# A change to a kernel

A Trainium2 kernel in raw Bass. Each change is traced through the code before it is run; then its result is given, and at the end why.

## The inputs

From the reference program:

~~~python
kernel_name = 'mk_vit_tower_cls_d1_tok_img1024_r4_1972a4'
~~~

The reference program's inputs, by name, type and shape:

~~~text
x: float32 [32, 64, 256, 4]
cls_tok: float32 [1, 1, 256]
L0_tok_Wq_w: float32 [64, 64]
L0_tok_Wq_b: float32 [64]
L0_tok_Wk_w: float32 [64, 64]
L0_tok_Wk_b: float32 [64]
L0_tok_Wv_w: float32 [64, 64]
L0_tok_Wv_b: float32 [64]
L0_tok_w_bias: float32 [256, 256]
L0_tok_out_w: float32 [256, 256]
L0_tok_out_b: float32 [256]
L0_tok_ln_g: float32 [256]
L0_tok_ln_b: float32 [256]
L0_tok_local_mask: bool [256, 256]
L0_attn_Wq: float32 [256, 256]
L0_attn_Wkv: float32 [256, 1280]
L0_attn_Wout: float32 [1024, 256]
L0_ffn_g1: float32 [256]
L0_ffn_Wq: float32 [256, 256]
L0_ffn_Wdkv: float32 [256, 128]
L0_ffn_Wuk: float32 [128, 256]
L0_ffn_Wuv: float32 [128, 256]
L0_ffn_Wo: float32 [256, 256]
L0_ffn_g2: float32 [256]
L0_ffn_gate_w: float32 [256, 8]
L0_ffn_w1: float32 [8, 256, 512]
L0_ffn_w2: float32 [8, 512, 256]
~~~

## The kernel

This version passes the check below. Parts that the changes do not touch are left out, as marked.

~~~python
from contextlib import ExitStack
import numpy as np
import concourse.bass as bass
from concourse import mybir
class Names:
    pass
F32 = mybir.dt.float32
F32R = mybir.dt.float32r
BF16 = mybir.dt.bfloat16
U8 = mybir.dt.uint8
I32 = mybir.dt.int32
U32 = mybir.dt.uint32
# ... lines 13 to 15 left out
P = 128
F, L, H = 64, 256, 4
MODEL = F * H
KT = MODEL // P
LT = L // P
SEQ = L + 1
HEADS, DK, DV = 16, 16, 64
# ... lines 23 to 31 left out
LN_EPS, RMS_EPS, L2_EPS = 1e-5, 1e-6, 1e-12
# ... lines 33 to 37 left out
def sbuf(nc, ctx, name, shape, dt=F32):
    return ctx.enter_context(nc.sbuf_tensor(name, shape, dt))
# ... lines 40 to 42 left out
def sems(nc, ctx, *names):
    held = [nc.alloc_semaphore(n) for n in names]
    ctx.callback(release, nc, held)
    return held
# ... lines 47 to 51 left out
def load_constants(nc, v, a):
    with ExitStack() as ctx:
# ... lines 54 to 69 left out
        sq = sbuf(nc, ctx, "c_sq", [1, 1536])
# ... lines 71 to 82 left out
        ps = ctx.enter_context(nc.psum_tensor("ps0", [P, 8, 512], F32))
        (zeroed, tables, ld_bd, ld_w, ld_mask, ld_bias, ld_cls, all_rows, mask_f, wb_ready, wbT, bias_split,
         cls_stats, cls_norm, cls_T, cls_Tc, cls_proj, cls_sq, cls_ss, cls_rn, cls_unit, cls_vb, cls_mul, cls_sum,
         cls_pair, cls_step, cls_v, identr, cls_lift, cls_rstd, powers, wv_high, ew_done) = sems(
# ... lines 87 to 92 left out
        def _(sp):
# ... lines 94 to 104 left out
            for n, b in enumerate((a.bk, a.bk, a.bv, a.bv, a.bk, a.bk, a.bv, a.bv)):
# ... lines 106 to 133 left out
        def _(pool):
            pool.memset(v.inv_root[:], -0.5).then_inc(powers, 1)
            pool.memset(v.root[:], 0.5).then_inc(powers, 1)
            pool.memset(v.ident[:], 0.0).then_inc(zeroed, 1)
# ... lines 138 to 150 left out
            pool.affine_select(out=v.ident[:], in_=v.ident[:], compare_op=ALU.not_equal, fill=1.0, base=0,
# ... lines 152 to 168 left out
            pool.tensor_copy(v.sel8[:].rearrange("p (g h) -> p g h", h=2),
                             v.ident[:].rearrange("p (g r) -> p g r", r=32)[:, :, 0:2])
            pool.tensor_copy(v.ident_bf[:], v.ident[:]).then_inc(identr, 1)
# ... lines 172 to 185 left out
        def _(act):
            act.wait_ge(ld_cls, 160)
            for k in range(KT):
                for h in range(2):
                    for e in range(2):
                        act.activation(v.wqk[:, k].rearrange("p (a h r e g) -> p h e a g r", a=4, h=2, e=2, g=2)[:, h, e],
                                       wqk0[:, k].rearrange("p (a g h e r) -> p h e a g r", a=4, h=2, e=2, g=2)[:, h, e],
                                       ACT.Copy)
            act.wait_ge(cls_proj, 1)
            act.activation(sq[:, 0:512], ps[0:1, 3, :], ACT.Square).then_inc(cls_sq, 1)
            act.activation(sq[:, 512:1536], ps[0:1, 4:6, :].rearrange("p a n -> p (a n)"),
# ... lines 197 to 201 left out
        def _(dve):
# ... lines 203 to 236 left out
            dve.tensor_reduce(ss[:, 0:32], sq[:, 0:512].rearrange("p (g d) -> p g d", d=DK), AX.X,
                              ALU.add).then_inc(cls_ss, 1)
            dve.tensor_reduce(ss[:, 32:48], sq[:, 512:1536].rearrange("p (g d) -> p g d", d=DV), AX.X,
                              ALU.add).then_inc(cls_ss, 1)
            dve.wait_ge(cls_ss, 2)
            dve.tensor_scalar(ss[:], ss[:], L2_EPS ** 2, None, ALU.max).then_inc(cls_lift, 1)
# ... lines 243 to 269 left out
            dve.wait_ge(cls_mul, 6)
            dve.tensor_reduce(sums[:], qkw[:].rearrange("p w (h d) -> p w h d", d=DK), AX.X, ALU.add).then_inc(cls_sum, 1)
            halves = v.ident[:].rearrange("p (h b d) -> p b h d", h=4, b=2)
# ... lines 273 to 279 stand in the diff
                return x.rearrange("p (c q e) -> p c e q", c=2, q=4)
            for k in range(KT):
                for r in range(3):
# ... lines 283 to 301 left out
        def _(pe):
            pe.wait_ge(tables, 1)
            pe.wait_ge(cls_norm, 1)
            for k in range(KT):
                last = pe.transpose(ps[:, 2, k:k + 1], cn[:, k * P:(k + 1) * P], v.ident[0:1, 0:1])
# ... lines 307 to 316 left out
            for s in range(LT):
                for t in range(LT):
                    last = pe.transpose(ps[:, s, t * P:(t + 1) * P], wb[:, t, s * P:(s + 1) * P], v.ident[:])
# ... lines 320 to 327 left out
def mixer_and_attention(nc, v, a, nb):
    with ExitStack() as ctx:
# ... lines 330 to 352 left out
        qsq = sbuf(nc, ctx, "qsq", [P, KT, L])
        ksq = sbuf(nc, ctx, "ksq", [P, KT, L])
        qm = sbuf(nc, ctx, "qm", [P, LT, HEADS])
        rq = sbuf(nc, ctx, "rq", [P, 2, LT, HEADS])
        km = sbuf(nc, ctx, "km", [P, LT, HEADS])
# ... lines 358 to 369 left out
        R = sbuf(nc, ctx, "R", [P, 2, 2, LT, L])
        PR = sbuf(nc, ctx, "PR", [P, 2, 2, LT, QCOLS])
# ... lines 372 to 377 stand in the diff
        orr = sbuf(nc, ctx, "orr", [P, LT, HEADS])
        onm = sbuf(nc, ctx, "onm", [P, LT, HEADS])
# ... lines 380 to 386 left out
        ps = ctx.enter_context(nc.psum_tensor("psA", [P, 8, 512], F32))
        (x_loaded, x2_ready, q_done, kv_done, eq_done, ek_done, ev_done, den_done, den_t, den_r, num_done, y_done,
         hpre_done, ln_stats, ln_rooted, ln_done, h1_done, ln2_stats, ln2_rooted, xn_done, xn_T, xT_done, xh_done,
         xl_done) = sems(
            nc, ctx, "x_loaded", "x2_ready", "q_done", "kv_done", "eq_done", "ek_done", "ev_done", "den_done", "den_t",
# ... lines 392 to 405 stand in the diff
            nc, ctx, "o_low", "o_lift", "o_rooted", "o_norms", "o_tanh", "o_scale", "sc_turned", "sc_hi", "sc_split",
            "sc_spread", "oT_done", "out_done", "h2_done", "h2_stored", "h1_kept", "pool_step")
        block = ctx.enter_context(nc.Block())
        x_flat = a.x.rearrange("n c l h -> n c (l h)")
# ... lines 410 to 416 stand in the diff
                eng.wait_ge(sem, n)
        def samples(eng, body, last_body):
# ... lines 419 to 425 left out
        def _(sp):
# ... lines 427 to 433 left out
            def keep_parts(tiles, rows, out):
                for n, part in enumerate(tiles):
# ... lines 436 to 438 left out
            def lay_out_keys(c, moved):
                for hh in range(2):
                    for at in (0, 32):
                        to = 64 * hh + at
                        sp.dma_start(ks[to:to + 32, 4 * c:4 * c + 4].bitcast(F32).rearrange("p m n -> p (m n)"),
                                     v.kparts[c, hh].rearrange("a (r m) n -> (a r) (m n)", m=4)).then_inc(moved, 16)
            def lay_out_queries(c, moved):
                for hh in range(2):
                    for at, n in ((0, 0), (32, 1)):
                        to = 64 * hh + at
# ... lines 449 to 451 left out
            def spread_heads(j, c):
                if c == 0:
                    sp.wait_ge(kl_done, j + 1)
                    keep_parts((kh, kl), v.kparts, k_out)
                    sp.wait_ge(ql_done, j + 1)
                    keep_parts((qh, ql, qh), v.qparts, q_out)
                    sp.wait_ge(k_out, 64 * j + 64)
                    lay_out_keys(0, moved0)
                    sp.wait_ge(q_out, 96 * j + 96)
                    lay_out_queries(0, moved0)
                else:
                    need(sp, sim_done, PAIRS * j)
                    lay_out_keys(1, moved1)
                    lay_out_queries(1, moved1)
# ... lines 466 to 476 left out
            with sp.Fori(1, nb - 3) as i:
                done, at, now = sp.snap(i - 1), sp.snap(i + 3), sp.snap(i + 1)
# ... lines 479 to 481 left out
                load_x(at)
# ... lines 483 to 495 left out
        def _(pool):
# ... lines 497 to 501 left out
            def keep_h1(i, d):
                need(pool, h2_done, i)
# ... lines 504 to 506 left out
            def class_parts(j, e):
                pool.wait_ge(prl_done, j + 1)
                need(pool, av_done, PAIRS * (j - 1))
                pool.tensor_tensor(psq[:], prl[:], prl[:], ALU.mult).then_inc(p_sq, 1)
                pool.wait_ge(p_sq, j + 1)
                pool.sem_inc(pool_step, 1)
                pool.tensor_copy(v.pcl[:, e, 0:L], psq[:]).then_inc(p_hi, 1)
                pool.wait_ge(racl_done, j + 1)
                pool.tensor_tensor(acl[:, e], racl[:], racl[:], ALU.mult).then_inc(acl_done, 1)
                pool.wait_ge(p_hi, j + 1)
                pool.wait_ge(acl_done, j + 1)
                pool.tensor_tensor(v.pcl[64:CROWS, e, 0:L], psq[64:CROWS], v.pcl[64:CROWS, e, 0:L].bitcast(F32),
                                   ALU.subtract).then_inc(p_ready, 1)
                pool.wait_ge(p_ready, j + 1)
# ... lines 521 to 549 left out
            pool.memset(qs[F:P, 0].bitcast(F32), 0.0).then_inc(other_rows, 1)
            pool.memset(qs[0:F, 1].bitcast(F32), 0.0).then_inc(other_rows, 1)
            pool.wait_ge(other_rows, 2)
# ... lines 553 to 555 left out
        def _(act):
# ... lines 557 to 564 left out
            def tokens_turned(j):
                act.wait_ge(xn_T, j + 1)
                act.activation(xT[:], ps[:, BXT, :].rearrange("p (k n) -> p k n", k=KT), ACT.Copy).then_inc(xT_done, 1)
                act.activation(xh[:], ps[:, BXT, :].rearrange("p (k n) -> p k n", k=KT), ACT.Copy).then_inc(xh_done, 1)
            def keys(j):
                act.wait_ge(kT_done, j + 1)
# ... lines 571 to 576 stand in the diff
                act.activation(racl[:], ps[:, BCLS, CLS:CLS + 32].rearrange("p (t g) -> p t g", t=LT),
                               ACT.Relu).then_inc(racl_done, 1)
            def values(j, n):
                t, half, bank = VPIECES[n]
                act.wait_ge(v_done, 4 * j + n + 1)
                act.activation(Vr[:, t, half * 512:(half + 1) * 512], ps[:, bank, :], ACT.Copy)
# ... lines 583 to 585 left out
            def queries(j):
                act.wait_ge(qT_done, j + 1)
                act.activation(qh[:], ps[:, BQT, :].rearrange("p (c n) -> p c n", c=KT), ACT.Copy)
                act.activation(qsq[:], ps[:, BQT, :].rearrange("p (c n) -> p c n", c=KT), ACT.Square).then_inc(q_sq, 1)
            def relu(i, p):
                act.wait_ge(sim_done, PAIRS * i + p + 1)
                need(act, prob_done, PAIRS * i + p - 1)
                act.activation(R[:, p % 2].rearrange("p a t n -> p t a n"),
                               ps[:, 0:2, :].rearrange("p t (a n) -> p t a n", a=2), ACT.Relu).then_inc(relu_done, 1)
            def take_outputs(i, d, p):
                act.wait_ge(av_done, PAIRS * i + p + 1)
                act.activation(oTs[:, d, p], ps[:, 2 + p % 2, 0:QCOLS], ACT.Copy).then_inc(o_copied, 1)
                act.activation(osq[:, p], ps[:, 2 + p % 2, 0:L], ACT.Square).then_inc(o_sq, 1)
            def sums_out(i, b):
                act.wait_ge(o_sums, 2 * i + b + 1)
                act.activation(osums[:], ps[:, SBANK[b], 0:L], ACT.Copy).then_inc(sums_copied, 1)
# ... lines 602 to 604 left out
            def front(j):
                mixer(j)
                tokens_turned(j)
                keys(j)
# ... lines 609 to 614 stand in the diff
            def sample(i, d, before, more):
                j = i + 1
                if before:
# ... lines 618 to 638 left out
                    keys(j)
                    queries(j)
                    values(j, 0)
# ... lines 642 to 647 stand in the diff
                    values(j, 2)
                    values(j, 3)
                    class_sims(j)
# ... lines 651 to 658 left out
        def _(dve):
# ... lines 660 to 668 left out
            def tokens(j):
                dve.wait_ge(x_loaded, 32 * j + 32)
                need(dve, hpre_done, j)
# ... lines 672 to 699 left out
            def first_norm(j, e):
                dve.wait_ge(ln_rooted, j + 1)
                dve.wait_ge(ln_done, LT * j + LT)
                need(dve, h1_kept, j - 1)
# ... lines 704 to 707 left out
                layer_norm_stats(j, [h1[:, e, t] for t in range(LT)], stats2, mv2, rstd2, ln2_stats)
            def second_norm(j, e):
                dve.wait_ge(ln2_rooted, j + 1)
# ... lines 711 to 719 stand in the diff
                dve.reciprocal(rk[:], km[:]).then_inc(k_inv, 1)
            def token_lows(j):
                dve.wait_ge(xh_done, j + 1)
                dve.tensor_tensor(xl[:], xT[:], xh[:].bitcast(F32), ALU.subtract).then_inc(xl_done, 1)
            def key_lows(j):
                dve.wait_ge(k_sq, j + 1)
                dve.tensor_tensor(kl[:], ps[:, BKT, :].rearrange("p (c n) -> p c n", c=KT), kh[:].bitcast(F32),
                                  ALU.subtract).then_inc(kl_done, 1)
            def query_lows(j):
                dve.wait_ge(q_sq, j + 1)
                dve.tensor_tensor(ql[:], ps[:, BQT, :].rearrange("p (c n) -> p c n", c=KT), qh[:].bitcast(F32),
                                  ALU.subtract).then_inc(ql_done, 1)
# ... lines 732 to 736 left out
            def value_lift(j, t):
                dve.wait_ge(v_ss, 4 * j + 2 * t + 2)
                dve.tensor_scalar(vsm[:, t], vss[:, t], L2_EPS ** 2, None, ALU.max).then_inc(v_lift, 1)
            def value_rows(j, e, t):
                dve.wait_ge(v_c, 2 * j + t + 1)
                dve.tensor_tensor(V[:, e, t].rearrange("p (g d) -> p g d", d=DV),
# ... lines 743 to 750 stand in the diff
            def prob(i, d, p):
                dve.wait_ge(relu_done, PAIRS * i + p + 1)
                need(dve, av_done, PAIRS * i + p - 1)
                dve.wait_ge(acl_done, i + 1)
# ... lines 755 to 757 left out
            def keep_sums(i, d, b):
                dve.wait_ge(o_ss, 2 * i + b + 1)
                dve.tensor_copy(ssb[:, d, :, 8 * b:8 * b + 8],
                                ps[:, SBANK[b], SUMS:SUMS + 16].rearrange("p (t h) -> p t h", t=LT)).then_inc(ss_done, 1)
            def output_norms(i, d):
                dve.wait_ge(ss_done, 2 * i + 2)
                dve.wait_ge(q_inv, i + 1)
# ... lines 765 to 771 left out
            def output_scale(i, d):
                dve.wait_ge(o_rooted, i + 1)
                dve.tensor_tensor(onm[:], oss[:, 1], orr[:], ALU.mult).then_inc(o_norms, 1)
                dve.tensor_scalar(orn[:], orr[:], 1 / L2_EPS, None, ALU.min).then_inc(o_norms, 1)
# ... lines 776 to 799 left out
            def front(j, e):
# ... lines 801 to 812 left out
                key_lows(j)
                query_lows(j)
                value_sums(j, 0)
# ... lines 816 to 826 stand in the diff
                prob(i, d, 0)
                if before:
                    keep_sums(i - 1, 1 - d, 1)
# ... lines 830 to 876 left out
                    value_sums(j, 1)
                    value_lift(j, 0)
# ... lines 879 to 890 stand in the diff
                output_norms(i, d)
                output_scale(i, d)
# ... lines 893 to 904 left out
        def _(pe):
            def mixer_queries(j):
                pe.wait_ge(x2_ready, j + 1)
                need(pe, v_sq, 4 * j)
                need(pe, q_lift, j)
                for hp in range(2):
# ... lines 911 to 916 stand in the diff
                    last = pe.matmul(ps[:, BK0 + t, hp * 256:hp * 256 + 256], x2[:, hp, t * P:(t + 1) * P],
                                     v.wkv_bd[:], start=False, stop=True, skip_group_check=True)
# ... lines 919 to 929 left out
            def mix_values(j):
                pe.wait_ge(ev_done, LT * j + LT)
                need(pe, ss_done, 2 * (j - 1))
                mix(j, BNUM, 1, num_done)
            def residual(j):
                pe.wait_ge(ev_done, LT * j + 1)
                for t in range(LT):
                    pe.matmul(ps[:, BPRE, t * MODEL:(t + 1) * MODEL], v.ones_bf[0:96, :], v.biasr[0:96, 512:768],
                              start=t == 0, stop=False, skip_group_check=True)
                for t in range(LT):
                    for hp in range(2):
                        pe.matmul(ps[:, BPRE, t * MODEL + hp * P:t * MODEL + hp * P + P], x2[:, hp, t * P:(t + 1) * P],
                                  v.ident[:], start=False, stop=False, skip_group_check=True)
            def mixer_output(j):
                pe.wait_ge(y_done, j + 1)
                for t in range(LT):
                    for hp in range(2):
                        last = pe.matmul(ps[:, BPRE, t * MODEL:(t + 1) * MODEL], yT[:, hp, t * P:(t + 1) * P],
                                         v.outw[:, hp, :], start=False, stop=True, skip_group_check=True)
                last.then_inc(hpre_done, 1)
            def turn_tokens(j):
                pe.wait_ge(xn_done, LT * j + LT)
                for k in range(KT):
                    for t in range(LT):
                        last = pe.transpose(ps[:, BXT, k * L + t * P:k * L + (t + 1) * P],
                                            xn[:, t, k * P:(k + 1) * P], v.ident[:])
# ... lines 956 to 965 left out
            def project_queries(j):
                need(pe, ss_done, 2 * j - 1)
                project(BQT, 0, qT_done)
            def project_values(j, n):
                t, half, bank = VPIECES[n]
                if n == 0:
                    pe.wait_ge(xh_done, j + 1)
                    need(pe, h2_done, j - 1)
                elif n == 1:
                    pe.wait_ge(kl_done, j + 1)
                elif n == 2:
                    pe.wait_ge(ql_done, j + 1)
# ... lines 978 to 984 left out
                    pe.wait_ge(xl_done, j + 1)
                for k in range(KT):
# ... lines 987 to 1004 stand in the diff
                for t in range(LT):
                    for k in range(KT):
# ... lines 1007 to 1016 stand in the diff
                    pe.wait_ge(moved0, 128 * i + 128)
                elif p == 4:
                    pe.wait_ge(moved1, 128 * i + 128)
                need(pe, relu_done, PAIRS * i + p)
                for t in range(LT):
                    last = pe.matmul(ps[:, t, :].rearrange("p (a n) -> p a n", a=2), ks[:, p, t * P:(t + 1) * P],
                                     qs[:, :, p, :], start=True, stop=True, skip_group_check=True)
                last.then_inc(sim_done, 1)
            def attend(i, d, p):
                if p == 0:
                    pe.wait_ge(p_ready, i + 1)
                    pe.wait_ge(v_ready, 2 * i + 2)
                need(pe, o_sq, PAIRS * i + p - 1)
                pe.wait_ge(prob_done, PAIRS * i + p + 1)
                pe.matmul(ps[:, 2 + p % 2, 0:QCOLS], v.vcls3[:, p * P:(p + 1) * P], v.pcl[:, d, :], start=True,
                          stop=False, skip_group_check=True)
                for t in range(LT):
                    for hh in range(2):
                        n = 2 * p + hh
                        last = pe.matmul(ps[64 * hh:64 * hh + 64, 2 + p % 2, 0:QCOLS], V[:, d, t, n * DV:(n + 1) * DV],
                                         PR[:, p % 2, hh, t, :], start=False, stop=True, skip_group_check=True)
                last.then_inc(av_done, 1)
            def head_sums(i, b):
                pe.wait_ge(o_sq, PAIRS * i + 4 * b + 4)
                if b == 0:
                    need(pe, oT_done, 4 * i)
                for g in range(4):
                    last = pe.matmul(ps[32 * g:32 * g + 32, SBANK[b], 0:L], v.half2[:], osq[:, 4 * b + g, :], start=True,
                                     stop=True, skip_group_check=True)
                last.then_inc(o_sums, 1)
            def turn_sums(i, b):
                pe.wait_ge(sums_copied, 2 * i + b + 1)
                for t in range(LT):
                    last = pe.matmul(ps[:, SBANK[b], SUMS + 8 * t:SUMS + 8 * t + 8], osums[:, t * P:(t + 1) * P], v.sel8[:],
                                     start=True, stop=True, skip_group_check=True)
                last.then_inc(o_ss, 1)
            def turn_scale(i, more):
# ... lines 1054 to 1056 left out
                for t in range(LT):
                    last = pe.transpose(ps[:, BSC, t * P:(t + 1) * P], osc[:, t, :], v.ident[:])
                last.then_inc(sc_turned, 1)
            def spread_scale(i, m, more):
# ... lines 1061 to 1066 left out
                for p in (2 * m, 2 * m + 1):
                    bank = 5 + 2 * (m % 2)
                    pe.matmul(ps[:, bank, p % 2 * L:(p % 2 + 1) * L], v.ind80[:, p * P:(p + 1) * P], scs[:], start=True,
                              stop=True, skip_group_check=True).then_inc(sc_spread, 1)
            def project_outputs(i, m):
                pe.wait_ge(oT_done, 4 * i + m + 1)
                for p in (2 * m, 2 * m + 1):
                    for t in range(LT):
                        last = pe.matmul(ps[:, BOUT, t * MODEL:(t + 1) * MODEL], OT[:, m % 2, p % 2, t * P:(t + 1) * P],
                                         v.wout[:, p, :], start=p == 0 and t == 0, stop=p == PAIRS - 1,
                                         skip_group_check=True)
                last.then_inc(out_done, 1)
            def front(j):
# ... lines 1080 to 1085 left out
                mixer_output(j)
                turn_tokens(j)
                project_keys(j)
# ... lines 1089 to 1099 stand in the diff
                if more:
                    mixer_queries(j)
                if before:
# ... lines 1103 to 1145 left out
                    project_keys(j)
                    project_queries(j)
                    project_values(j, 0)
# ... lines 1149 to 1164 stand in the diff
                turn_sums(i, 1)
                turn_scale(i, False)
                spread_scale(i, 0, False)
# ... lines 1168 to 1176 left out
def class_tokens(nc, v, a, nb):
    NP = PAIRS * nb
    NT = NP // P
    with ExitStack() as ctx:
        sq = sbuf(nc, ctx, "b_sq", [P, NP])
# ... lines 1182 to 1203 left out
        ps = ctx.enter_context(nc.psum_tensor("psB", [P, 8, 512], F32))
        (squared, norms_sum, norms, tanhed, scaled, unit, attn_out, h2_done, stat, y_done, ysq_done, rms, hn_done,
         hn_T, hT_done, c_done, cT_done, kv_done, v_copied, k_copied, vT_done, v_turned, spread, sc_turned,
         o_done, x_done, stored, lifted, rooted, x_clear, tables, ld_gate) = sems(
# ... lines 1208 to 1224 left out
        def _(pool):
            pool.memset(v.xcls[:], 0.0).then_inc(x_clear, 1)
            pool.wait_ge(lifted, 2)
            power(pool, nrm[:], ssum[:], v.root).then_inc(norms, 1)
            power(pool, rnm[:], ssm[:], v.inv_root).then_inc(norms, 1)
# ... lines 1230 to 1246 left out
        def _(act):
            act.activation(sq[:], oc, ACT.Square).then_inc(squared, 1)
            act.wait_ge(norms, 1)
# ... lines 1250 to 1253 left out
        def _(dve):
            dve.wait_ge(norms_sum, 1)
            dve.tensor_copy(ssum[:], ps[:, 0, 0:2 * NT].rearrange("p (c h) -> p c h", h=2)).then_inc(lifted, 1)
            dve.tensor_scalar(ssm[:], ps[:, 0, 0:2 * NT].rearrange("p (c h) -> p c h", h=2), L2_EPS ** 2, None, ALU.max).then_inc(lifted, 1)
            dve.wait_ge(tanhed, 1)
            dve.wait_ge(norms, 2)
# ... lines 1260 to 1299 left out
        def _(pe):
            pe.wait_ge(squared, 1)
            for c in range(NT):
                last = pe.matmul(ps[:, 0, 2 * c:2 * c + 2], sq[:, c * P:(c + 1) * P], v.half2[:, 0:2], start=True, stop=True,
                                 skip_group_check=True)
            last.then_inc(norms_sum, 1)
            pe.wait_ge(spread, 1)
            for c in range(NT):
                last = pe.transpose(ps[:, 7, c * P:(c + 1) * P], scx[:, c].rearrange("p h d -> p (h d)"), v.ident[:])
# ... lines 1309 to 1315 left out
            for k in range(KT):
                last = pe.transpose(ps[:, 2, k * nb:(k + 1) * nb], hn[:, k * P:(k + 1) * P], v.ident[0:nb, 0:nb])
# ... lines 1318 to 1323 left out
            for c in range(2):
                pe.matmul(ps[:, 6, c * nb:(c + 1) * nb], v.wukp[:, c * P:(c + 1) * P], cT[:], start=True, stop=True,
                          skip_group_check=True)
            pe.matmul(ps[0:nb, 4, 0:MODEL], cT[:], v.wuv[:], start=True, stop=True).then_inc(kv_done, 1)
            pe.wait_ge(v_copied, 1)
            for k in range(KT):
                last = pe.transpose(ps[:, 5, k * nb:(k + 1) * nb], vrow[:, k * P:(k + 1) * P], v.ident[0:nb, 0:nb])
# ... lines 1331 to 1335 left out
def latent_attention(nc, v, a, nb):
    with ExitStack() as ctx:
# ... lines 1338 to 1383 left out
        both = sbuf(nc, ctx, "r_both", [P, LT, NEXP], BF16)
# ... lines 1385 to 1392 left out
        ps = ctx.enter_context(nc.psum_tensor("psC", [P, 8, 512], F32))
        w_loaded, idle_row, idle_clear = sems(nc, ctx, "m_w_loaded", "m_idle_row", "m_idle_clear")
        (pad_done, preset, h2_loaded, vl_done, stored, ln_stats, rooted, y_done, kept, hn_done, hn_T, hT_done, lat_done,
         cT_done, k_done, k_copied, v_done, v_copied, q_done, q_copied, kcls_done, pool_step) = sems(
# ... lines 1397 to 1399 left out
        (s_done, max_done, nm_done, qx_done, t_done, own_done, own_exp, exp_done, vl_ready, pv_done, o_copied, back_done,
         rec_done, on_done, on_turned, oT_done, wo_done, x_done, base_done, add_done, ow_done) = sems(
# ... lines 1402 to 1404 left out
        (x_sq, rms, r_rooted, z_done, z_copied, z_turned, zT_done, lg_done, lg_read, rank_step, ranked, chosen, eb_done,
         ex_done, counted, placed, slot_step, gate_step, slots, rows_out) = sems(
# ... lines 1407 to 1412 left out
        def need(eng, sem, n):
            if not isinstance(n, int) or n > 0:
                eng.wait_ge(sem, n)
# ... lines 1416 to 1428 left out
        def _(sp):
            def load_h2(j, d, loaded):
                need(sp, h2_loaded, loaded)
# ... lines 1432 to 1437 left out
            def sample(i, d, before, behind):
                at = (i, i + 2, i - 1, 2 * i + 2, 16 * i + 32)
                if not isinstance(i, int):
                    at = [sp.snap(n) for n in at]
                now, two, back, kept_at, h2_at = at
# ... lines 1443 to 1484 left out
        def _(pool):
# ... lines 1486 to 1488 left out
            def keep(j, d):
                need(pool, base_done, j - 1)
# ... lines 1491 to 1557 left out
        def _(act):
            def copy_turned(j):
                act.wait_ge(hn_T, j + 1)
                act.activation(hT[:], ps[:, BA, :].rearrange("p (k n) -> p k n", k=KT), ACT.Copy).then_inc(hT_done, 1)
            def copy_latent(j):
                act.wait_ge(lat_done, j + 1)
                act.activation(cT[:, 1:SEQ], ps[:, BA, 0:L], ACT.Copy).then_inc(cT_done, 1)
# ... lines 1565 to 1570 left out
            def copy_queries(j, d, c):
                act.wait_ge(q_done, 2 * j + c + 1)
                for b in range(2):
                    act.activation(qT[:, d, 2 * c + b, :], ps[:, (BA, BB)[c], 0:L], ACT.Copy,
                                   scale=v.half[:, b:b + 1]).then_inc(q_copied, 1)
            def copy_values(j, d):
                act.wait_ge(v_done, j + 1)
                act.activation(V[:, d, :, :, 0:DK], ps[:, BA, :].rearrange("p (t h d) -> p t h d", t=LT, d=DK),
                               ACT.Copy).then_inc(v_copied, 1)
            def copy_output(i, g):
                act.wait_ge(pv_done, 4 * i + g + 1)
                act.activation(oa[:, g % 2, :], ps[:, OB + g % 2, 0:L], ACT.Copy).then_inc(o_copied, 1)
            def copy_turned_output(i):
                act.wait_ge(on_turned, i + 1)
                act.activation(oT[:], ps[:, BB, :].rearrange("p (k n) -> p k n", k=KT), ACT.Copy).then_inc(oT_done, 1)
# ... lines 1586 to 1592 left out
            def token_squares(i, rows):
                need(act, x_done, i)
                need(act, rms, i)
                for t in range(LT):
                    act.activation(rsq[:, t], rows[:, t], ACT.Square, accum_out=ms[:, 0, t:t + 1]).then_inc(x_sq, 1)
            def copy_turned_tokens(i):
                act.wait_ge(z_turned, i)
                need(act, lg_done, LT * i - LT)
                act.activation(zT[:], ps[:, BA, :].rearrange("p (k n) -> p k n", k=KT), ACT.Copy).then_inc(zT_done, 1)
# ... lines 1602 to 1856 left out
        def _(pe):
# ... lines 1858 to 1884 left out
            def last_values(j):
                pe.wait_ge(cT_done, j + 1)
                pe.matmul(ps[:, OB + 1, L:2 * L], cT[:, SEQ - P:SEQ], v.wuv[:],
                          start=True, stop=True, skip_group_check=True).then_inc(vl_done, 1)
# ... lines 1889 to 1917 left out
            def counts(i):
# ... lines 1919 to 1922 left out
                for t in range(LT):
                    for later in range(t + 1, LT + 1):
                        c = FREE + later * NEXP
                        last = pe.matmul(ps[:, CNB, c:c + NEXP], v.ones_bf[:], both[:, t], start=False, stop=True,
                                         skip_group_check=True)
# ... lines 1928 to 1946 left out
            def turn_maxima(i, g):
                n = 4 * i + g
                need(pe, o_copied, n - 1)
                for t in (1, 0):
                    pe.wait_ge(max_done, LT * n + LT - t)
                    last = pe.transpose(ps[:, OB + g % 2, L + t * P:L + (t + 1) * P],
                                        nm[:, g % 2, t].rearrange("p h r -> p (h r)"), v.ident[:])
                last.then_inc(nm_done, 1)
            def mask_keys(i, g, first=None):
# ... lines 1956 to 1958 left out
                for h in range(4):
                    pe.matmul(ps[:, h, :].rearrange("p (a n) -> p a n", a=2)[:, :, 0:P + 1], v.ident_bf[:], v.causal_k[:],
                              start=True, stop=False, skip_group_check=True)
            def lowered_scores(i, d, g):
                pe.wait_ge(qx_done, 4 * i + g + 1)
                for t in range(LT):
                    for h in range(4):
                        rows = slice(32 * h, 32 * h + 32)
                        last = pe.matmul(ps[:, h, t * L:L + t * (P + 1)], kT[rows, d, g, t * P:(t + 1) * P],
                                         qx[rows, g % 2, t * (P - 1):L], start=False, stop=True, skip_group_check=True)
                        if t and h % 2:
                            last.then_inc(t_done, 1)
            def weigh(i, d, g, more=False):
# ... lines 1972 to 1977 left out
                for t in range(LT):
                    for h in range(4):
                        last = pe.matmul(ps[32 * h:32 * h + 32, OB + g % 2, t * (P - 1):L], V[:, d, t, 4 * g + h, :],
                                         PT[:, g % 2, h, t * L:L + t * (P + 1)], start=t == 0, stop=t == LT - 1,
                                         skip_group_check=True)
                last.then_inc(pv_done, 1)
            def turn_back(i, c):
# ... lines 1985 to 1987 left out
                else:
                    pe.wait_ge(k_copied, min(2 * i + 4, 2 * nb))
                    need(pe, zT_done, i)
                for g in range(2):
                    for t in range(LT):
                        last = pe.transpose(ps[:, (BA, BB)[c], g * L + t * P:g * L + (t + 1) * P],
                                            oa[:, g, t * P:(t + 1) * P], v.ident[:])
                last.then_inc(back_done, 1)
            def turn_output(i):
                pe.wait_ge(on_done, 4 * i + 4)
                for k in range(KT):
                    for t in range(LT):
                        last = pe.transpose(ps[:, BB, k * L + t * P:k * L + (t + 1) * P], on[:, t, k * P:(k + 1) * P],
                                            v.ident[:])
                last.then_inc(on_turned, 1)
            def output(i, t):
                pe.wait_ge(oT_done, i + 1)
                for k in range(KT):
                    last = pe.matmul(ps[:, BB, t * MODEL:(t + 1) * MODEL], oT[:, k, t * P:(t + 1) * P], v.wo[:, k, :],
                                     start=k == 0, stop=k == KT - 1, skip_group_check=True)
# ... lines 2008 to 2076 left out
def load_experts(nc, v, a):
    with ExitStack() as ctx:
# ... lines 2079 to 2092 left out
        after, pairs_before = (table(n_tab, dt=I32) for _ in range(2))
# ... lines 2094 to 2096 left out
        hi_done, spent_done, rows_out, out_step, misc = sems(nc, ctx, "w_hi", "w_spent", "p_rows_out", "p_out_step",
                                                             "d_misc")
        step, wait_step, tails, cleared = sems(nc, ctx, "p_step", "p_wait_step", "p_tails", "p_cleared")
# ... lines 2100 to 2118 left out
        def _(act):
            for h, _, raw, e in parts:
                act.activation(h[:, e], raw[:, e], ACT.Copy).then_inc(hi_done, 1)
        @block.gpsimd
        def _(pool):
# ... lines 2124 to 2136 left out
            for n, (d, piece) in enumerate(unsent):
# ... lines 2138 to 2198 left out
def experts(nc, v, out):
    with ExitStack() as ctx:
# ... lines 2201 to 2205 left out
        S = sbuf(nc, ctx, "e_S", [P, 2, HID])
# ... lines 2207 to 2210 left out
        ps = ctx.enter_context(nc.psum_tensor("psE", [P, 8, 512], F32))
        x_loaded = sems(nc, ctx, *[f"e_x{d}" for d in range(XD)])
        x_T, x_hi, x_lo, hid_done, silu_done, s_T, s_hi, s_lo, w2_done, y_done, y_free, y_clear, added0, added1 = sems(
# ... lines 2214 to 2262 left out
        def _(act):
            def x_high(d, n):
                act.wait_ge(x_T, n)
                act.activation(xh[:, d].rearrange("p k n -> p (k n)"), ps[:, XB + d, 0:MODEL],
                               ACT.Copy).then_inc(x_hi, 1)
# ... lines 2268 to 2270 left out
            def s_high(d, n):
                act.wait_ge(s_T, n)
                act.activation(sh[:, d].rearrange("p k n -> p (k n)"), ps[:, SB + d, :], ACT.Copy).then_inc(s_hi, 1)
# ... lines 2274 to 2313 left out
        def _(pe):
            now = [pe.alloc_register(f"expert_now{n}") for n in range(XD)]
            ahead = [pe.alloc_register(f"expert_next{n}") for n in range(XD)]
            def read_experts(regs, at):
                pe.load(regs, v.tile_e[0:1, bass.ds(at, XD)])
# ... lines 2319 to 2377 left out
def first_weights(nc, ctx, v):
# ... lines 2379 to 2382 left out
    v.wq_bd = sbuf(nc, ctx, "wq_bd", [P, P])
    v.outw = sbuf(nc, ctx, "outw", [P, 2, MODEL])
    v.g_ln = sbuf(nc, ctx, "g_ln", [P, MODEL])
# ... lines 2386 to 2392 stand in the diff
    v.wkc = sbuf(nc, ctx, "wkc", [P, KT, CROWS])
    v.wqc = sbuf(nc, ctx, "wqc", [P, KT, HEADS])
    v.vcls3 = sbuf(nc, ctx, "vcls3", [CROWS, 1024], F32R)
    v.pcl = sbuf(nc, ctx, "pcl3", [CROWS, 2, QCOLS], F32R)
def front_stages(nc, v, a, nb, held):
    with ExitStack() as ctx:
# ... lines 2399 to 2408 left out
        v.ident = sbuf(nc, ctx, "ident", [P, P])
# ... lines 2410 to 2427 left out
        v.earlier = sbuf(nc, ctx, "earlier", [P, P], BF16)
# ... lines 2429 to 2531 left out
~~~

## The check

Each version is built for the chip and then run in the instruction-level simulator with its race detector on. The run must end, and the outputs must be finite and agree with the reference within bounds. A version can fail by a data race, a semaphore race, a deadlock, NaN or inf, wrong values, a read of memory that it has not written, or a refusal by the build. The simulator fills memory that was never written with NaN and refuses most reads of bytes that still belong to an earlier tile. The race detector takes semaphore waits and drains, with what follows from them, as order. Queue order serves between TensorE's matmuls and transposes, except in the row-tile case below; on another engine it does not order a compute instruction's write after an earlier compute instruction's read, whatever the distance. It also counts as data races, when nothing orders them, two engines on one PSUM bank and 32-partition quadrant, reads included; two matmuls from different row tiles of one tiling mode into one bank and quadrant; and two Pool instructions in which different Q7 cores both read or both write the same 16 partitions, the cores being counted from each operand's start partition. A wait on an engine's compute instruction covers its earlier compute instructions. Most reads of SBUF or PSUM bytes last written under another tensor's name are refused, padding included.

## Change 1, to the kernel above

~~~diff
--- before.py
+++ after.py
@@ -273,7 +273,10 @@
             dve.tensor_reduce(v.half[:], halves, AX.XY, ALU.add)
             for b in range(2):
                 dve.tensor_reduce(v.onerow[:, b:b + 1], halves[:, 1 - b, :, 0], AX.X, ALU.add)
-            dve.tensor_reduce(v.ind8[:].rearrange("p (m h) -> p m h", h=2),
+            dve.memset(v.ind8[:, 8:32], 0.0)
+            dve.tensor_copy(v.sel32[:].rearrange("p (g m) -> p g m", g=4),
+                            v.ident[:].rearrange("p (g r) -> p g r", g=4)[:, :, 0:8])
+            dve.tensor_reduce(v.ind8[:, 0:8].rearrange("p (m h) -> p m h", h=2),
                               v.ident[:].rearrange("p (h r m) -> p m h r", h=2, m=4), AX.X, ALU.add)
             dve.wait_ge(cls_sum, 1)
             def pairs(x):
@@ -372,6 +375,7 @@
         oTs = sbuf(nc, ctx, "oTs", [P, 2, PAIRS, QCOLS])
         osq = sbuf(nc, ctx, "osq", [P, PAIRS, L])
         osums = sbuf(nc, ctx, "osums", [P, L])
+        nsums = sbuf(nc, ctx, "nsums", [P, L])
         ssb = sbuf(nc, ctx, "ssb", [P, 2, LT, HEADS])
         oss = sbuf(nc, ctx, "oss", [P, 2, LT, HEADS])
         osm = sbuf(nc, ctx, "osm", [P, LT, HEADS])
@@ -392,14 +396,14 @@
             "den_r", "num_done", "y_done", "hpre_done", "ln_stats", "ln_rooted", "ln_done", "h1_done", "ln2_stats",
             "ln2_rooted", "xn_done", "xn_T", "xT_done", "xh_done", "xl_done")
         (kT_done, k_sq, cls_done, prl_done, racl_done, k_lift, k_inv, v_done, v_sq, v_ss, v_lift, v_rn, v_c,
-         v_ready, p_sq, p_hi, p_ready, acl_done, qT_done, q_sq, qn_done, q_lift, q_inv) = sems(
+         v_ready, p_sq, p_hi, p_ready, acl_done, qT_done, q_sq, norms_turned, norms_copied, q_lift, q_inv) = sems(
             nc, ctx, "kT_done", "k_sq", "cls_done", "prl_done", "racl_done", "k_lift", "k_inv", "v_done",
             "v_sq", "v_ss", "v_lift", "v_rn", "v_c", "v_ready", "p_sq", "p_hi", "p_ready", "acl_done", "qT_done",
-            "q_sq", "qn_done", "q_lift", "q_inv")
+            "q_sq", "norms_turned", "norms_copied", "q_lift", "q_inv")
         (sim_done, relu_done, prob_done, av_done, o_copied, o_sq, o_ss, ss_done, cleared) = sems(
             nc, ctx, "sim_done", "relu_done", "prob_done", "av_done", "o_copied", "o_sq", "o_ss", "ss_done", "cleared")
-        kl_done, ql_done, k_out, q_out, moved0, moved1, o_sums, sums_copied, kn_done, other_rows = sems(
-            nc, ctx, "kl_done", "ql_done", "k_out", "q_out", "moved0", "moved1", "o_sums", "sums_copied", "kn_done",
+        kl_done, ql_done, k_out, q_out, moved0, moved1, o_sums, sums_copied, norms_summed, other_rows = sems(
+            nc, ctx, "kl_done", "ql_done", "k_out", "q_out", "moved0", "moved1", "o_sums", "sums_copied", "norms_summed",
             "other_rows")
         (o_low, o_lift, o_rooted, o_norms, o_tanh, o_scale, sc_turned, sc_hi, sc_split, sc_spread, oT_done, out_done,
          h2_done, h2_stored, h1_kept, pool_step) = sems(
@@ -410,7 +414,7 @@
         BQ, BK0, BK1, BDEN, BNUM, BPRE = 5, 6, 7, 5, 4, 6
         BXT, BKT, BQT, BCLS, BSC, BOUT = 6, 5, 7, 6, 7, 4
         VPIECES = ((0, 0, 4), (0, 1, 5), (1, 0, 7), (1, 1, 4))
-        CLS, KN, QN, SUMS = 256, 320, 352, 256
+        CLS, NORMS, SUMS = 256, 320, 256
         SBANK = (7, 4)
         def need(eng, sem, n):
             if not isinstance(n, int) or n > 0:
@@ -571,6 +575,9 @@
                 need(act, moved1, 128 * j)
                 act.activation(kh[:], ps[:, BKT, :].rearrange("p (c n) -> p c n", c=KT), ACT.Copy)
                 act.activation(ksq[:], ps[:, BKT, :].rearrange("p (c n) -> p c n", c=KT), ACT.Square).then_inc(k_sq, 1)
+            def norm_rows(j):
+                act.wait_ge(norms_summed, j + 1)
+                act.activation(nsums[:], ps[:, BCLS, 0:L], ACT.Copy).then_inc(norms_copied, 1)
             def class_sims(j):
                 act.wait_ge(cls_done, j + 1)
                 act.activation(prl[:], ps[0:CROWS, BCLS, 0:L], ACT.Relu).then_inc(prl_done, 1)
@@ -609,6 +616,7 @@
                 queries(j)
                 values(j, 0)
                 values(j, 1)
+                norm_rows(j)
                 values(j, 2)
                 values(j, 3)
                 class_sims(j)
@@ -642,6 +650,7 @@
                 relu(i, 6)
                 if more:
                     values(j, 1)
+                    norm_rows(j)
                 take_outputs(i, d, 5)
                 relu(i, 7)
                 if more:
@@ -711,9 +720,11 @@
                 for t in range(LT):
                     dve.tensor_scalar(xn[:, t], h1[:, e, t], mv2[:, t, 0:1], rstd2[:, 1, t:t + 1], ALU.subtract,
                                       ALU.mult).then_inc(xn_done, 1)
+            def norms(w):
+                return ps[:, BCLS, NORMS:NORMS + 64].rearrange("p (t w g) -> p w t g", t=LT, w=2)[:, w]
             def key_norms(j):
-                dve.wait_ge(kn_done, j + 1)
-                dve.tensor_scalar(km[:], ps[:, BCLS, KN:KN + 32].rearrange("p (t g) -> p t g", t=LT), L2_EPS ** 2, None,
+                dve.wait_ge(norms_turned, j + 1)
+                dve.tensor_scalar(km[:], norms(1), L2_EPS ** 2, None,
                                   ALU.max).then_inc(k_lift, 1)
                 dve.wait_ge(k_lift, j + 1)
                 need(dve, v_c, 2 * j)
@@ -743,8 +754,8 @@
                                   Vr[:, t].rearrange("p (g d) -> p g d", d=DV),
                                   vc[:, t].unsqueeze(2).to_broadcast([P, HEADS, DV]), ALU.mult).then_inc(v_ready, 1)
             def query_norms(j, e):
-                dve.wait_ge(qn_done, j + 1)
-                dve.tensor_scalar(qm[:], ps[:, BCLS, QN:QN + 32].rearrange("p (t g) -> p t g", t=LT), L2_EPS ** 2, None,
+                dve.wait_ge(norms_turned, j + 1)
+                dve.tensor_scalar(qm[:], norms(0), L2_EPS ** 2, None,
                                   ALU.max).then_inc(q_lift, 1)
                 dve.wait_ge(q_lift, j + 1)
                 dve.reciprocal(rq[:, e], qm[:]).then_inc(q_inv, 1)
@@ -816,11 +827,11 @@
                 value_sums(j, 1)
                 value_lift(j, 0)
                 key_norms(j)
+                query_norms(j, e)
                 value_sums(j, 2)
                 value_sums(j, 3)
                 value_lift(j, 1)
                 value_rows(j, e, 0)
-                query_norms(j, e)
                 value_rows(j, e, 1)
             def sample(i, d, before, more):
                 j, e = i + 1, 1 - d
@@ -879,12 +890,12 @@
                 prob(i, d, 7)
                 if more:
                     key_norms(j)
+                    query_norms(j, e)
                     tokens(j + 1)
                     value_sums(j, 2)
                     value_sums(j, 3)
                     value_lift(j, 1)
                     value_rows(j, e, 0)
-                    query_norms(j, e)
                     value_rows(j, e, 1)
             def last(i, d):
                 keep_sums(i, d, 1)
@@ -911,6 +922,8 @@
                     last = pe.matmul(ps[:, BQ, hp * 256:hp * 256 + 256], v.wq_bd[:], x2[:, hp, :], start=True, stop=True)
                 last.then_inc(q_done, 1)
             def mixer_keys(j, t):
+                if t == 0:
+                    need(pe, racl_done, j)
                 pe.matmul(ps[:, BK0 + t, :], v.ones_bf[0:96, :], v.biasr[0:96, 0:512], start=True, stop=False,
                           skip_group_check=True)
                 for hp in range(2):
@@ -987,18 +1000,24 @@
                     last = pe.matmul(ps[:, bank, :], xl[:, k, t * P:(t + 1) * P], v.wvh[:, k, cols], start=False,
                                      stop=k == KT - 1)
                 last.then_inc(v_done, 1)
-            def norm_sums(sq, at):
-                for t in range(LT):
+            def row_norms(j):
+                pe.wait_ge(k_sq, j + 1)
+                pe.wait_ge(q_sq, j + 1)
+                for w, sq in enumerate((qsq, ksq)):
                     for c in range(2):
-                        col = at + 16 * t + 8 * c
-                        last = pe.matmul(ps[:, BCLS, col:col + 8], sq[:, c, t * P:(t + 1) * P], v.ind8[:], start=True,
-                                         stop=True, skip_group_check=True)
-                return last
-            def key_sums(j):
-                pe.wait_ge(k_sq, j + 1)
-                norm_sums(ksq, KN).then_inc(kn_done, 1)
+                        g = 2 * w + c
+                        last = pe.matmul(ps[32 * g:32 * g + 32, BCLS, 0:L], v.ind8[:], sq[:, c, :], start=True, stop=True,
+                                         skip_group_check=True)
+                last.then_inc(norms_summed, 1)
+            def turn_norms(j):
+                pe.wait_ge(norms_copied, j + 1)
+                for t in range(LT):
+                    col = NORMS + 32 * t
+                    last = pe.matmul(ps[:, BCLS, col:col + 32], nsums[:, t * P:(t + 1) * P], v.sel32[:], start=True,
+                                     stop=True, skip_group_check=True)
+                last.then_inc(norms_turned, 1)
             def class_products(j):
-                pe.wait_ge(k_lift, j + 1)
+                pe.wait_ge(q_lift, j + 1)
                 for k in range(KT):
                     pe.matmul(ps[0:CROWS, BCLS, 0:L], v.wkc[:, k, :], xT[:, k, :], start=k == 0, stop=k == KT - 1,
                               skip_group_check=True)
@@ -1007,10 +1026,6 @@
                         last = pe.matmul(ps[:, BCLS, CLS + 16 * t:CLS + 16 * t + 16], xT[:, k, t * P:(t + 1) * P],
                                          v.wqc[:, k, :], start=k == 0, stop=k == KT - 1, skip_group_check=True)
                 last.then_inc(cls_done, 1)
-            def query_sums(j):
-                pe.wait_ge(q_sq, j + 1)
-                pe.wait_ge(racl_done, j + 1)
-                norm_sums(qsq, QN).then_inc(qn_done, 1)
             def sim(i, p):
                 if p == 0:
                     pe.wait_ge(other_rows, 2)
@@ -1089,11 +1104,11 @@
                 project_queries(j)
                 project_values(j, 0)
                 project_values(j, 1)
-                key_sums(j)
+                row_norms(j)
                 project_values(j, 2)
+                turn_norms(j)
                 project_values(j, 3)
                 class_products(j)
-                query_sums(j)
             def sample(i, d, before, more):
                 j = i + 1
                 sim(i, 0)
@@ -1149,16 +1164,15 @@
                 sim(i, 6)
                 if more:
                     project_values(j, 1)
+                    row_norms(j)
                 attend(i, d, 5)
                 sim(i, 7)
                 if more:
-                    key_sums(j)
+                    turn_norms(j)
                     project_values(j, 2)
                     project_values(j, 3)
                     class_products(j)
                 attend(i, d, 6)
-                if more:
-                    query_sums(j)
                 attend(i, d, 7)
             def last(i, d):
                 head_sums(i, 1)
@@ -2386,7 +2400,8 @@
     v.b_ln = sbuf(nc, ctx, "b_ln", [P, MODEL])
     v.nbq = sbuf(nc, ctx, "nbq", [P, 1])
     v.biasr = sbuf(nc, ctx, "biasr", [P, 768], BF16)
-    v.ind8 = sbuf(nc, ctx, "ind8", [P, 8])
+    v.ind8 = sbuf(nc, ctx, "ind8", [P, 32])
+    v.sel32 = sbuf(nc, ctx, "sel32", [P, 32])
     v.sel8 = sbuf(nc, ctx, "sel8", [P, 8])
     v.ind80 = sbuf(nc, ctx, "ind80", [CROWS, HEADS * DV], F32R)
     v.ewT = sbuf(nc, ctx, "ewT", [P, LT, L])
~~~

### Trace

1. The diff, in order.
 - load_constants, DVE: `ind8` columns 8:32 get a memset, new `sel32` is copied out of `ident`, and the old reduction targets `ind8[:, 0:8]`.
 - New SBUF tensor `nsums` [P, 256] fp32.
 - Semaphores: `qn_done` becomes `norms_turned` and `norms_copied`; `kn_done` becomes `norms_summed`.
 - Constants: `KN`, `QN` become `NORMS` = 320.
 - ACT: new `norm_rows`, called after `values(j, 1)` in `front` and `sample`.
 - DVE: `norms(w)` view; `key_norms` and `query_norms` wait on `norms_turned`; `query_norms` moves up behind `key_norms`.
 - PE: `mixer_keys` gains `need(pe, racl_done, j)` at t = 0; `row_norms` and `turn_norms` replace `key_sums` and `query_sums`; `class_products` waits on `q_lift`.
 - `ind8` widens to [P, 32]; `sel32` [P, 32] is added.

2. Constants. `ident` columns viewed as (g r) with g=4 and cut to 0:8 give `sel32[32g+m, 8g+m] = 1`. All 32 columns are written. `ind8` is written by the memset (8:32) and the reduction (0:8), which are disjoint and together complete. Is `ident` ready for the copy? The reduction of `halves` from the same `ident` stands earlier in the DVE queue, so its wait precedes this copy too. fp32 copies and memset in SBUF are legal on VectorE. No read of these two tables follows in the constants block's printed lines.

3. Arithmetic. `row_norms` uses g = 2w + c: w=0, c=0 is rows 0:32 (queries, first chunk); w=1, c=1 is rows 96:128 (keys, second chunk). lhsT is [128, 32], rhs [128, 256], output [32, 256], so the shapes agree. Row 32g+m holds head column m for m < 8, and zero for m = 8..31. All 128 rows are written, so `nsums` has no NaN rows. `turn_norms` computes `nsums[:, t*128:...].T @ sel32`, sending row 32g+m to column 320+32t+8g+m = 320+32t+16w+8c+m. `norms(w)` reads (t w g), that is 32t+16w+g with g = 8c+m. The old column was at+16t+8c+m, so head order is the same. w=0 goes to `qm` and w=1 to `km`, matching `enumerate((qsq, ksq))`. Columns 320:384 stay inside bank 6.

4. PSUM bits. The four `row_norms` matmuls have separate quadrants, each with start=True, and nothing accumulates across them. `turn_norms` t=1 clears the bits of t=0 but not its data, as the Trainium skill's PSUM page says of `first_mm`. `class_products` then begins its own groups. All these matmuls use K=128, so no row tiles differ; only column tiles do.

5. Bank 6 (BCLS, also BXT, BK0, BPRE) in time, for sample j. ACT reads it as BXT into `xT` and `xh`. Could `row_norms` write during that? `project_values(j, 0)` has `pe.wait_ge(xh_done, j + 1)` ahead of it, and `xh` is the second copy. ACT `norm_rows` reads after `norms_summed` j+1. PE work before `turn_norms` is `attend(i, d, 5)` in bank 3 and `sim(i, 7)` in banks 0 and 1, or in `front` `project_values(j, 2)` in bank 7. None is bank 6. `turn_norms` waits on `norms_copied` j+1. DVE reads columns 320:384 after `norms_turned` j+1; PE touches bank 6 next in `class_products` behind `q_lift` j+1. That increment is on the second DVE read, and the wait covers the first.

6. Removed wait. `query_sums` held `pe.wait_ge(racl_done, j + 1)`, which kept later bank 6 writes off ACT's `prl` and `racl` reads. The next writer is `mixer_keys(j+1, 0)`. It waits for `racl_done` ≥ j+1, and the `racl` read stands after `prl` on ACT. For j=0 the need is skipped, with no earlier reader. The writers between use other banks: `attend` 2 or 3, `sim` 0 and 1, `mixer_queries` 5, `head_sums` 4. Closed by the added line.

7. SBUF reuse. `nsums` of j+1 is overwritten after `norms_summed` j+2, whose increment follows the `turn_norms` read of j on PE. `ksq` and `qsq` of j+1 are overwritten by `keys`/`queries`; ACT's earlier `norm_rows(j)` waited on `norms_summed`, whose last matmul follows all reads of both. `qm` of j against the reciprocal of j-1 on DVE: queue order alone does not serve there. The reciprocal precedes `value_rows(j-1, e, 1)`, whose `v_ready` 2i+2 is waited on in `attend(i, d, 0)` on PE before `row_norms(j)`; `norms_turned` carries that back to DVE. `rq[:, e]` was last read by `output_scale(i-1)`; DVE's `output_scale_turned(i-1)` waits on `o_scale` afterwards. Its exact place in `sample` is left out, but its results feed the output of sample i-1. `racl` and `prl` on Pool: `acl_done` i+1 is waited on by `prob`, ahead of `q_lift` on DVE, hence ahead of `cls_done`.

8. Does the earlier `q_lift` weaken `need(pe, q_lift, j)` in `mixer_queries`? It no longer implies `value_sums(2)`, `value_sums(3)` and `value_rows(0)`. The printed `value_lift` and `value_rows` use SBUF tensors `vss`, `Vr`, `vc`; the body of `value_sums` is left out. Bank 5 is guarded by `need(pe, v_sq, 4 * j)` separately.

9. Cycles, sample i. PE: sim 6, values 1, `row_norms` (k_sq and q_sq come from earlier ACT calls), attend 5, sim 7, `turn_norms`, values 2 and 3, `class_products`, attend 6 and 7. ACT: relu 6, values 1, `norm_rows`, outputs 5, relu 7, values 2 and 3, class sims. DVE: `prob(7)` needs relu 7 and attend 5, both ahead of `turn_norms`' consumers; then `key_norms` and `query_norms`. `class_products` gets `q_lift` without needing attend 6. In `front`, `norm_rows` follows values 1 on ACT, and DVE's sums 1 precede `key_norms`; values 2 and 3 on ACT need no later norm. No cycle appears. `racl_done` i+1 comes from ACT's preceding sample or `front`.

10. Names and space. The unpacked lists and strings grow alike, by one semaphore. No printed use of `kn_done`, `qn_done`, `KN` or `QN` remains. SBUF grows by 1024+96+128 = 1248 bytes per partition; the total cannot be formed.

11. Weighing. The riskiest new access is the reuse of bank 6 after the `racl` read, closed by `need(pe, racl_done, j)`; next is the 320:384 read against `class_products`, closed by `q_lift`. The layouts and the order hold together, so the forecast is a pass, with residual risk in the unprinted lines.

Verdict before the run: it passes the check (chance of passing: 88 in 100).

### Result

The version passed the check. It also gave the right result on a Trainium2 chip.

## Why change 1 passed

A near version failed with a data race:

~~~text
PsumBankConflict: PSUM bank conflict (core 0): PE WRITE(psA) and the earlier Activation READ(psA) both use PSUM bank 6, partitions 0-31, and nothing orders them: the earlier instruction is Activation instruction #32 and engine PE is only synchronized with Activation instructions through #30.
Prior Instruction I-755 : ACT Activation out=[dt.float32@racl_set:[[32, 128], [1, 32]]] in=[dt.float32@psA_set+3328:[[4096, 128], [1, 32]], 0, 1, 0] func=ActivationFunctionType.Relu  update:S[racl_done]++1
[cut]
~~~

From that version to this one:

~~~diff
--- before.py
+++ after.py
@@ -923,4 +923,6 @@
                 last.then_inc(q_done, 1)
             def mixer_keys(j, t):
+                if t == 0:
+                    need(pe, racl_done, j)
                 pe.matmul(ps[:, BK0 + t, :], v.ones_bf[0:96, :], v.biasr[0:96, 0:512], start=True, stop=False,
                           skip_group_check=True)
@@ -1002,6 +1004,4 @@
                 pe.wait_ge(k_sq, j + 1)
                 pe.wait_ge(q_sq, j + 1)
-                need(pe, racl_done, j)
-                need(pe, q_lift, j)
                 for w, sq in enumerate((qsq, ksq)):
                     for c in range(2):
~~~

Most exposed is PSUM bank 6 from one sample to the next. `class_sims(j)` on ACT reads `BCLS` (bank 6) into `prl`, then `racl`. The removed `query_sums` waited with `pe.wait_ge(racl_done, j + 1)`, so in the kernel before the change TensorE could not go on to the next sample's bank 6 writes until both reads were done. With it gone, `mixer_keys(j+1, 0)` writes `ps[:, BK0 + t, :]`, also bank 6. The new `need(pe, racl_done, j)` at `t == 0` there requires `racl_done` ≥ j+1 for sample j+1.

The near version had that wait only in `row_norms`, which comes after the mixer, token turning and projections. Its message names the ACT read: out `racl_set`, `psA_set+3328`, which is 6·512 + 256, bank 6 column `CLS`. PE was ordered only through #30, while the read is #32. The PE instruction is not named; it is likely the first bias matmul of `mixer_keys`. The differing lines move the wait before that write and drop `need(pe, q_lift, j)` from `row_norms`, where `class_products` already waits on `q_lift`.

The deciding rule is in the message and the check, and the Trainium skill's PSUM page agrees: two engines must not use one bank and quadrant unordered, at any columns.

The trace in hindsight. The forecast was right. Step 6 decided it: it listed the wait lost with `query_sums`, found `mixer_keys(j+1, 0)` as the next bank 6 writer, and closed it with `need(pe, racl_done, j)`. The 1248 bytes, the columns 320:384, the banks and the semaphore counts recompute. Step 7's `rq[:, e]` reuse and step 8's `value_sums` rest partly on left-out lines, and step 10 could form no SBUF total; the pass settles these for the simulator and build, and the chip run gave right results.

To carry over. When a block is removed or moved, list the waits it carried and find the first later write to each bank they protected; the replacement wait must stand before that write, not merely before the new code that uses the bank.
